# A change to a kernel

A Trainium2 kernel in raw Bass. Each change is traced through the code before it is run; then its result is given, and at the end why.

## The inputs

From the reference program:

~~~python
kernel_name = 'mk_dlrm_tower_d1_rec_r8_d1bef4'
~~~

The reference program's inputs, by name, type and shape:

~~~text
dense_ctx: float32 [2048, 16]
ids: int32 [2048, 26]
tbl_0: float32 [1250, 32]
tbl_1: float32 [1250, 32]
tbl_2: float32 [125000, 32]
tbl_3: float32 [125000, 32]
tbl_4: float32 [1000, 32]
tbl_5: float32 [1250, 32]
tbl_6: float32 [1250, 32]
tbl_7: float32 [1000, 32]
tbl_8: float32 [1250, 32]
tbl_9: float32 [1000, 32]
tbl_10: float32 [1250, 32]
tbl_11: float32 [12500, 32]
tbl_12: float32 [1250, 32]
tbl_13: float32 [12500, 32]
tbl_14: float32 [1250, 32]
tbl_15: float32 [125000, 32]
tbl_16: float32 [1250, 32]
tbl_17: float32 [1250, 32]
tbl_18: float32 [1250, 32]
tbl_19: float32 [1000, 32]
tbl_20: float32 [125000, 32]
tbl_21: float32 [12500, 32]
tbl_22: float32 [125000, 32]
tbl_23: float32 [12500, 32]
tbl_24: float32 [1000, 32]
tbl_25: float32 [1250, 32]
W_top1: float32 [272, 512]
b_top1: float32 [512]
W_top2: float32 [512, 256]
b_top2: float32 [256]
W_top3: float32 [256, 1]
L0_rec_W1: float32 [128, 26, 26]
L0_rec_b1: float32 [128]
L0_rec_W2: float32 [128, 128, 26]
L0_rec_b2: float32 [128]
~~~

## The kernel

This version passes the check below. Parts that the changes do not touch are left out, as marked.

~~~python
from contextlib import ExitStack
import concourse.bass as bass
from concourse import mybir
fp32 = mybir.dt.float32
int32 = mybir.dt.int32
bf16 = mybir.dt.bfloat16
fp32r = mybir.dt.float32r
ALU = mybir.AluOpType
ACT = mybir.ActivationFunctionType
NP = 128
B, F, K = 2048, 26, 32
H = 128
ND = 16
N1, N2 = 512, 256
TILES = B // NP
Q = NP // K
GROUPS = NP // Q
HALF = GROUPS // 2
UNIT = 2
UNITS = GROUPS // UNIT
BANK = 512
HF = F // 2
def tri(r):
    return r * (r + 1) // 2
NPAIR = tri(HF)
CONST = NPAIR
FIELD0 = 96
ROWS = FIELD0 + HF
ONE = F
TS = F + 1
LOW = 64
UPPER = CONST + 1 - LOW
SMALL = 7
TALL = 10
P28, N28 = 0, HF - 1
NU_LAST, MU_SMALL, MU_TALL = 0, 1, 1 + SMALL
P1, N1S = P28 + N28, 4
CROSS = [(0, 4), (4, 7), (7, 10), (10, 13)]
ONE_UPPER = [(1, 3), (2, 3)]
NPACK = P1 + N1S
KP = 96 + UPPER
V_ONE, V_P1 = 0, 1
V_OTHER = V_P1 + N1S
V_OWN = V_OTHER + HF
V_P28 = V_OWN + HF - SMALL
NV = V_P28 + N28
PARTS = 3
SHORTS = 10
PER_BANK = 5
MARK_UNITS = (1, 4, 6, 8, 10, 12, 14, 15)
MARK_TERMS = (6, 12, 18, 24, 30)
EARLY, AHEAD = 12, 6
def short_fields(rows):
    return sorted(range(F), key=lambda f: rows[f])[:SHORTS]
def build(nc, dense_ctx, ids, short_ids, tables, W_top1, b_top1, W_top2, b_top2, W_top3, W1, b1, W2, b2, out):
    ctx = ExitStack()
    with ctx:
        def sb(name, shape, dt=fp32):
            return ctx.enter_context(nc.sbuf_tensor(name, shape, dt))
        def sem(name):
            return ctx.enter_context(nc.semaphore(name))
        SHORT = short_fields([table.shape[0] for table in tables])
        short_rows_of = [tables[f].shape[0] for f in SHORT]
        SIZES = sorted(set(short_rows_of))
        CHUNK = max(n for n in range(1, NP + 1) if all(size % n == 0 for size in SIZES))
        CHUNKS = [size // CHUNK for size in SIZES]
        OF_SIZE = [[o for o in range(SHORTS) if short_rows_of[o] == size] for size in SIZES]
        FIRST_CHUNK = [sum(rows // CHUNK for rows in short_rows_of[:o]) for o in range(SHORTS + 1)]
        ALL_CHUNKS = FIRST_CHUNK[SHORTS]
        assert all(short_rows_of[o] <= short_rows_of[o + 1] for o in range(SHORTS - 1))
        BY_CHUNK = [min(o for o in range(SHORTS) if short_rows_of[o] > c * CHUNK) for c in range(CHUNKS[-1])]
        ONEHOT_AT = [sum(SHORTS - BY_CHUNK[d] for d in range(c)) for c in range(CHUNKS[-1] + 1)]
        BY_FIELD = sorted(SHORT)
        ROW_PARTS = [BY_FIELD[j:j + PER_BANK] for j in range(0, SHORTS, PER_BANK)]
        idx = sb("idx", [NP, TILES * F], int32)
        emb = [sb(f"emb{n}", [NP, F * K]) for n in range(2)]
        embT = [sb(f"embT{n}", [NP, GROUPS, F]) for n in range(2)]
        diag = sb("diag", [NP, GROUPS, Q, F + 1])
        PAIRS_SIZE, PACK_SIZE = 2 * HALF * 2 * ROWS, NPACK * NP
        work = sb("work", [NP, PAIRS_SIZE + PACK_SIZE])
        pairs = work[:, 0:PAIRS_SIZE].rearrange("p (n g c x) -> p n g c x", n=2, g=HALF, c=2)
# ... lines 82 to 86 left out
        top1_hi, top1_lo = (sb(f"top1_{part}", [NP, 2, N1], fp32r) for part in ("hi", "lo"))
        top1d = sb("top1d", [3 * K, N1 + N2], fp32r)
        top2_hi, top2_lo = (sb(f"top2_{part}", [NP, N1 // NP, N2], fp32r) for part in ("hi", "lo"))
        top3 = sb("top3", [NP, N2])
        b2k = sb("b2k", [NP, 1])
        denseT = sb("denseT", [3 * K, B], fp32r)
        z_hi, z_lo = (sb(f"z_{part}", [NP, 2, 2, NP], fp32r) for part in ("hi", "lo"))
        h1_hi, h1_lo = (sb(f"h1_{part}", [NP, N1], fp32r) for part in ("hi", "lo"))
# ... lines 95 to 102 left out
        T_SIZE = 2 * TS * NP
        cut = [0, 0]
        def part_of_tsum(n, size):
            cut[n] += size
            assert cut[n] <= T_SIZE
            return t_area[:, n * T_SIZE + cut[n] - size:n * T_SIZE + cut[n]]
        w2raw = part_of_tsum(0, H * F).rearrange("p (i m) -> p i m", m=F)
        w1raw = part_of_tsum(0, F * F).rearrange("p (r c) -> p r c", c=F)
        MOVED = HF * F * HF
# ... lines 112 to 125 left out
        TOP_AT = TILES * 3 * K // H
# ... lines 127 to 131 left out
        assert PACK_SIZE <= PAIRS_SIZE // 2
        last_h1_hi, last_h1_lo = (part[:, :, :, :].rearrange("p a n b -> p (a n b)") for part in (z_hi, z_lo))
        psum = ctx.enter_context(nc.psum_tensor("psum", [NP, 8, BANK], fp32))
        T_BANKS = 3
        z_ps = psum[:, 3, :]
        def h2_ps(t):
            return psum[:, 7 if isinstance(t, int) and t == TILES - 1 else 6, 0:N2]
        h1_ps = psum[:, 4:6, :].rearrange("p c (a n b) -> p (c a) n b", n=2, b=NP)
        def h1_parts(t):
            if isinstance(t, int) and t == TILES - 1:
                return last_h1_hi, last_h1_lo
            return h1_hi[:, :], h1_lo[:, :]
        def rows_ps(part):
            return psum[:, 7 - part, 0:PER_BANK * PARTS * K]
        w1_in, w2_in, b1_in, b2_in = sem("w1_in"), sem("w2_in"), sem("b1_in"), sem("b2_in")
        dense_in, top_in, top3_in = sem("dense_in"), sem("top_in"), sem("top3_in")
        idx_in = sem("idx_in")
# ... lines 149 to 170 left out
        t_full, t_out = sem("t_full"), sem("t_out")
        progress = sem("progress")
        z_full, z_out = sem("z_full"), sem("z_out")
        h1_full, h1_out = sem("h1_full"), sem("h1_out")
        top1_in, top1_ready = sem("top1_in"), sem("top1_ready")
        top2_in, top2_ready = sem("top2_in"), sem("top2_ready")
        z_lo_ready, h1_lo_ready = sem("z_lo_ready"), sem("h1_lo_ready")
        h2_full, y_ready = sem("h2_full"), sem("y_ready")
        stored = sem("stored")
        def rows_in(i, n, c):
            later = sum(f // HF == c for f in range(F) if f not in SHORT)
            return 16 * (later * i + (HF if n == 0 else later))
# ... lines 183 to 186 left out
        for j, (lo, hi) in enumerate(CROSS):
# ... lines 188 to 206 left out
        DENSE_JOBS = TILES * NP // BANK
        AFTER_W2T = DENSE_JOBS + len(w2T_jobs)
        AFTER_MOVED = AFTER_W2T + F
        AFTER_V0 = AFTER_MOVED + (JOBS_W1 + len(v_jobs)) // 2
        AFTER_V1 = AFTER_V0 + (len(v_jobs) - JOBS_W1) // 4
        PREPS = AFTER_MOVED + len(v_jobs)
        def prep_bank(n):
            return psum[:, 4 + n % 4, :]
        def marks_in(t):
            rows, layer, cross = t + 1 >= 1, t >= 3, t != 1
            return len(MARK_UNITS) + 2 * rows + layer + len(MARK_TERMS) * cross
        block = ctx.enter_context(nc.Block())
        @block.sync
        def _(eng):
            def load_ids_all(t):
                eng.dma_start(ids_all[:, :, :].rearrange("p j b -> p (j b)"),
                              short_ids[bass.ds(t, 1), :].broadcast_to([CHUNK, SHORTS * NP])).then_inc(ids_in, 16)
            by_quadrant = ids.rearrange("(g q t) f -> q g (t f)", g=GROUPS, q=Q)
            for q in range(Q):
                eng.dma_start(idx[K * q:K * q + K, :], by_quadrant[q]).then_inc(idx_in, 16)
            eng.dma_start(dense_raw.rearrange("p t c -> p (t c)"), dense_ctx.rearrange("(p t) c -> p (t c)", p=NP))\
                .then_inc(dense_in, 16)
            eng.dma_start(w1raw.rearrange("p r c -> p (r c)"), W1.rearrange("h r c -> h (r c)")).then_inc(w1_in, 16)
            eng.dma_start(w2raw.rearrange("p i m -> p (i m)"), W2.rearrange("h i m -> h (i m)")).then_inc(w2_in, 16)
            eng.wait_ge(top_zero, 1)
            for at in (0, K, 2 * K):
                eng.dma_start(top_raw[at:at + ND, 0:N1], W_top1[2 * H:2 * H + ND, :]).then_inc(top_in, 16)
                eng.dma_start(top_raw[at + ND:at + ND + 1, N1:N1 + N2], b_top2.rearrange("(o n) -> o n", o=1)).then_inc(top_in, 16)
                eng.dma_start(top_raw[at + ND:at + ND + 1, 0:N1], b_top1.rearrange("(o n) -> o n", o=1)).then_inc(top_in, 16)
            for c in range(2):
                eng.dma_start(w1p[:, c, NPAIR:NPAIR + 1], b1.rearrange("(h o) -> h o", o=1)).then_inc(b1_in, 16)
            eng.dma_start(b2k[:, :], b2.rearrange("(h o) -> h o", o=1)).then_inc(b2_in, 16)
            for size, of in enumerate(OF_SIZE):
                for j, o in enumerate(of):
                    n = CHUNKS[size]
                    eng.dma_start(raw_tables[size][:, j * n:(j + 1) * n, :].rearrange("p c k -> p (c k)"),
                                  tables[SHORT[o]].rearrange("(p c) k -> p (c k)", c=n)).then_inc(short_in[size], 16)
            eng.dma_start(top1_raw, W_top1[0:2 * H, :].rearrange("(a p) n -> p a n", p=NP)).then_inc(top1_in, 16)
            eng.dma_start(top2_raw, W_top2.rearrange("(a p) n -> p a n", p=NP)).then_inc(top2_in, 16)
            load_ids_all(1)
            eng.dma_start(top3[:, :], W_top3.rearrange("n o -> o n").broadcast_to([NP, N2])).then_inc(top3_in, 16)
            for t in range(2, TILES):
                eng.wait_ge(left_ready, t - 1)
                load_ids_all(t)
            eng.wait_ge(y_ready, TILES)
            eng.dma_start(out.rearrange("(p t) o -> p (t o)", p=NP), y[:, :]).then_inc(stored, 16)
            eng.wait_ge(stored, 16)
        LOADS_TOP = 9
        @block.gpsimd
        def _(eng):
            eng.memset(ident[:, :], 0.0).then_inc(ident_zero, 1)
            eng.wait_ge(ident_zero, 1)
            eng.affine_select(out=ident[:, :], in_=ident[:, :], compare_op=ALU.not_equal, fill=1.0, base=0,
                              pattern=[[-1, NP]], channel_multiplier=1).then_inc(ident_ready, 1)
            for size, n in enumerate(CHUNKS):
                eng.iota(first_row_int[:, size:size + 1], pattern=[[0, 1]], base=0, channel_multiplier=n).then_inc(rows_known, 1)
            def gather(t, marks):
                n = t % 2
                fields = [f for f in range(F) if f not in SHORT or t == 0]
                held = None
                for f, mark in zip(fields, marks):
                    if mark is not None and mark != held:
                        eng.wait_ge(*mark)
                        eng.nop(nofuse=True)
                        held = mark
                    eng.indirect_dma_start(
                        emb[n][:, f * K:(f + 1) * K], None, tables[f],
                        bass.IndirectOffsetOnAxis(ap=idx[:, t * F + f:t * F + f + 1], axis=0),
                    ).then_inc(gathered[n][f // HF], 16)
            eng.wait_ge(idx_in, 16 * Q)
            eng.nop(nofuse=True)
            later = F - SHORTS
            gather(0, [None] * EARLY + [(prep_full, AFTER_W2T + 2 * k + 1) for k in range(HF)]
                   + [(prep_full, AFTER_MOVED + 2 * k + 1) for k in range(F - EARLY - HF)])
            at = AFTER_MOVED + 2 * (F - EARLY - HF)
            gather(1, [(prep_full, n) for n in range(at + 1, AFTER_V1 + 1, 2)] + [(t_full, u) for u in range(2, UNITS + 1, 2)]
                   + [(prep_full, AFTER_V1 + 1)] * later)
            steps = [sum(marks_in(t) for t in range(u)) for u in range(TILES)]
            first = len(MARK_UNITS)
            for t in range(2, TILES):
                eng.wait_ge(embT_ready, 2 * (t - 1))
                lo = first if t == 2 else steps[t - 1] - later + AHEAD
                hi = steps[t - 1] + AHEAD
                marks = [(prep_full, n) for n in range(AFTER_V1 + 1, PREPS + 1)] if t == 2 else []
                count = later - len(marks)
                lo = max(lo, 0 if t == 2 else steps[t - 2] + AHEAD)
                marks += [(progress, lo + 1 + k * (hi - lo) // count) for k in range(count)]
                gather(t, marks)
            eng.wait_ge(t_full, UNITS * (TILES - 1) + UNITS // 2)
            eng.memset(last_packs[:, :, :], 0.0).then_inc(last_packs_zero, 1)
        @block.vector
        def _(eng):
# ... lines 299 to 335 left out
            def make_onehot(t):
                eng.wait_ge(ids_in, 16 * t)
                for size, of in enumerate(OF_SIZE):
                    mine = slice(of[0], of[-1] + 1)
                    last = nc.vector.tensor_scalar(ids_left[:, mine, :], ids_all[:, mine, :],
                                                   first_row[0:CHUNK, size:size + 1], None, ALU.subtract)
                last.then_inc(left_ready, 1)
                eng.wait_ge(left_ready, t)
                for c in range(CHUNKS[-1]):
                    last = nc.vector.tensor_scalar(onehot[:, ONEHOT_AT[c]:ONEHOT_AT[c + 1], :], ids_left[:, BY_CHUNK[c]:SHORTS, :],
                                                   float(c), None, ALU.is_equal)
                last.then_inc(onehot_ready, 1)
            def make_rows(t, n):
                for part, fields in enumerate(ROW_PARTS):
                    eng.wait_ge(rows_full, 2 * (t - 1) + part + 1)
                    of_field = rows_ps(part).rearrange("p (j a k) -> p j k a", a=PARTS, k=K)
                    runs = [j for j, f in enumerate(fields) if j == 0 or fields[j - 1] != f - 1] + [PER_BANK]
                    for lo, hi in zip(runs, runs[1:]):
                        last = nc.vector.tensor_reduce(
                            emb[n][:, fields[lo] * K:(fields[lo] + hi - lo) * K].rearrange("p (j k) -> p j k", k=K),
                            of_field[:, lo:hi], mybir.AxisListType.X, ALU.add)
                last.then_inc(rows_ready, 1)
# ... lines 358 to 382 left out
            def make_extra(c, own):
                eng.wait_ge(prep_out, AFTER_W2T + HF * (c + 1))
                for x in range(HF):
                    halves = moved[c][:, x, x:F, x]
                    last = nc.vector.tensor_scalar(halves, halves, 0.5, None, ALU.mult)
                last.then_inc(dve_own, 1)
                own += 1
                eng.wait_ge(dve_own, own)
                by_x = moved[c].rearrange("p x y z -> p y z x")
                for r in range(HF):
                    at = tri(r)
                    nc.vector.memset(extra[c][:, r, at + r:at + r + 1], 0.0)
                    last = nc.vector.tensor_tensor(extra[c][:, r + 1:F, at:at + r + 1], moved[c][:, r, r + 1:F, 0:r + 1],
                                                   by_x[:, r + 1:F, r, 0:r + 1], ALU.add)
                    if r:
                        last = nc.vector.tensor_copy(extra[c][:, r, at:at + r], by_x[:, r, r, 0:r])
                last.then_inc(extra_ready, 1)
                return own
# ... lines 401 to 421 left out
            def pack(t, n):
                into = packs
                if isinstance(t, int) and t == TILES - 1:
                    into = last_packs
                    eng.wait_ge(last_packs_zero, 1)
                elif not (isinstance(t, int) and t < 1):
                    eng.wait_ge(z_full, t)
                eng.wait_ge(t_out, UNITS * t + UNITS)
                for c in range(2):
                    first, second = 32 * 2 * c, 32 * (2 * c + 1)
                    own_at, other_at = c * TS + c * HF, c * TS + (1 - c) * HF
                    upper = slice(LOW, LOW + UPPER)
                    nc.vector.tensor_copy(into[first:first + UPPER, P28:P28 + N28, :],
                                          tsum[upper, n, other_at:other_at + N28, :])
                    nc.vector.tensor_copy(into[second:second + UPPER, P28 + NU_LAST, :],
                                          tsum[upper, n, other_at + N28, :])
                    nc.vector.tensor_copy(into[second:second + tri(SMALL), P28 + MU_SMALL:P28 + MU_SMALL + SMALL, :],
                                          tsum[0:tri(SMALL), n, own_at:own_at + SMALL, :])
                    nc.vector.tensor_copy(into[second:second + UPPER, P28 + MU_TALL:P28 + MU_TALL + HF - TALL, :],
                                          tsum[upper, n, own_at + TALL:own_at + HF, :])
                    quadrant, slot = ONE_UPPER[c]
                    nc.vector.tensor_copy(into[32 * quadrant:32 * quadrant + UPPER, P1 + slot, :],
                                          tsum[upper, n, c * TS + ONE, :])
                for j, (lo, hi) in enumerate(CROSS):
                    last = nc.vector.tensor_copy(into[32 * j:32 * j + HF, P1:P1 + hi - lo, :],
                                                 tsum[FIELD0:ROWS, n, HF + lo:HF + hi, :])
                last.then_inc(pieces_out, 1)
                eng.wait_ge(pieces_out, t + 1)
                for dst, src, count in ((HF, TS, HF), (SMALL, TS + HF + SMALL, HF - SMALL), (ONE, TS + ONE, 1)):
                    last = nc.vector.tensor_copy(tsum[LOW:2 * LOW, n, dst:dst + count, :],
                                                 tsum[0:LOW, n, src:src + count, :])
                last.then_inc(packs_ready, 1)
            def z_low(t, n):
                eng.wait_ge(z_out, t + 1)
                nc.vector.tensor_tensor(z_lo[:, 0, n, :], z_ps[:, 0:NP], z_hi[:, 0, n, :].bitcast(fp32), ALU.subtract)
                nc.vector.scalar_tensor_tensor(z_lo[:, 1, n, :], z_ps[:, NP:2 * NP], b2k[:, 0:1],
                                               z_hi[:, 1, n, :].bitcast(fp32), ALU.add, ALU.subtract)\
                    .then_inc(z_lo_ready, 1)
            def h1_low(t, n):
                hi, lo = h1_parts(t)
                eng.wait_ge(h1_out, t + 1)
                nc.vector.scalar_tensor_tensor(lo.rearrange("p (a b) -> p a b", b=NP), h1_ps[:, :, n, :], 0.0,
                                               hi.bitcast(fp32).rearrange("p (a b) -> p a b", b=NP),
                                               ALU.max, ALU.subtract).then_inc(h1_lo_ready, 1)
            def make_y(t):
                eng.wait_ge(h2_full, t + 1)
                nc.vector.scalar_tensor_tensor(h2_ps(t), h2_ps(t), 0.0, top3[:, :], ALU.max, ALU.mult,
                                               accum_out=y[:, bass.ds(t, 1)]).then_inc(y_ready, 1)
            def transposes(t, i, n):
                e = embT[n][:, :, :]
                for c in range(2):
                    eng.wait_ge(gathered[n][c], rows_in(i, n, c))
                    if c == 0 and not (isinstance(t, int) and t < 2):
                        eng.wait_ge(diag_ready, 2 * t - 2)
                    nc.vector.transpose(e[:, :, c * HF:(c + 1) * HF].rearrange("p g m -> p m g"),
                                        emb[n][:, c * HF * K:(c + 1) * HF * K].rearrange("p (m k) -> p m k", k=K))\
                        .then_inc(embT_ready, 1)
                eng.wait_ge(embT_ready, 2 * t + 2)
# ... lines 480 to 493 left out
            def tile(t, i, n):
                make_rows(t, n)
                eng.wait_ge(rows_ready, t)
                transposes(t, i, n)
                known = isinstance(t, int)
                make_pairs(t, n, (lambda: make_onehot(t + 1)) if not known or t + 1 < TILES else None)
                if not known or t >= 2:
                    z_low(t - 2, n)
                if not known or t >= 4:
                    make_y(t - 4)
                if not known or t >= 2:
                    pack(t - 1, 1 - n)
                if not known or t >= 3:
                    h1_low(t - 3, 1 - n)
            own = make_extra(1, own)
            transposes(0, 0, 0)
            eng.wait_ge(extra_ready, 1)
# ... lines 511 to 522 left out
                tile(t, t // 2, t % 2)
            pack(TILES - 1, 1)
            make_y(TILES - 4)
            h1_low(TILES - 3, 1)
            z_low(TILES - 2, 0)
            z_low(TILES - 1, 1)
            make_y(TILES - 3)
            for t in range(TILES - 2, TILES):
                h1_low(t, t % 2)
            for t in range(TILES - 2, TILES):
                make_y(t)
        @block.scalar
        def _(eng):
            eng.wait_ge(zero_ready, 1)
            nc.scalar.copy(diag[:, :, :, :].rearrange("p g q m -> p (g q m)"),
                           zero[:, :].broadcast_to([NP, GROUPS * Q * (F + 1)])).then_inc(diag_zero, 1)
            nc.scalar.copy(v[:, V_OWN:NV, :].rearrange("p s h -> p (s h)"), zero[:, :].broadcast_to([NP, (NV - V_OWN) * H]))\
                .then_inc(v_zero, 1)
            for n in range(DENSE_JOBS):
                eng.wait_ge(prep_full, n + 1)
                nc.scalar.copy(denseT[:, BANK * n:BANK * n + BANK], prep_bank(n)[0:3 * K, :]).then_inc(prep_out, 1)
            for n, ms in enumerate(w2T_jobs, DENSE_JOBS):
                eng.wait_ge(prep_full, n + 1)
# ... lines 546 to 552 left out
            def v_out(lo, hi):
                for n in range(lo, hi):
                    eng.wait_ge(prep_full, n + 1)
                    for a, count, row, end, at, s in v_jobs[n - AFTER_MOVED][1]:
                        last = nc.scalar.copy(v[at:at + end - row, s:s + count, :],
                                              prep_bank(n)[row:end, a * H:(a + count) * H].rearrange("p (s h) -> p s h", h=H))
                    last.then_inc(prep_out, 1)
            def fill_diag(t, n, half, quadrants=range(Q)):
                eng.wait_ge(embT_ready, 2 * t + 2)
                if not (isinstance(t, int) and t < 1):
                    eng.wait_ge(t_full, UNITS * t - UNITS + (UNITS // 2) * (half + 1))
                g = slice(HALF * half, HALF * half + HALF)
                for q in quadrants:
                    part = slice(K * q, K * q + K)
                    last = nc.scalar.copy(diag[part, g, q, 0:F],
                                          embT[n][part, g, :])
                if Q - 1 in quadrants:
                    last.then_inc(diag_ready, 1)
            def unit_out(t, n, u):
                if u == 0 and isinstance(t, int) and t == 0:
                    eng.wait_ge(extra_ready, 2)
                if u == 0 and not (isinstance(t, int) and t < 2):
                    eng.wait_ge(z_full, t - 1)
                    eng.wait_ge(packs_ready, t - 1)
                eng.wait_ge(t_full, UNITS * t + u + 1)
                columns = UNIT * Q
                src = psum[0:ROWS, u % T_BANKS, 0:columns * 2 * TS].rearrange("p (b s) -> p s b", b=columns)
                dst = tsum[0:ROWS, n, :, columns * u:columns * u + columns]
                nc.scalar.copy(dst, src).then_inc(t_out, 1)
            def z_move(t, i, n):
                if not (isinstance(i, int) and i < 1):
                    eng.wait_ge(h1_full, i)
                eng.wait_ge(z_full, t + 1)
                nc.scalar.copy(z_hi[:, 0, n, :], z_ps[:, 0:NP])
                nc.scalar.activation(z_hi[:, 1, n, :], z_ps[:, NP:2 * NP], ACT.Identity, bias=b2k[:, 0:1]).then_inc(z_out, 1)
            def h1_move(t, i, n):
                hi, _ = h1_parts(t)
                if isinstance(t, int) and t == TILES - 1:
                    eng.wait_ge(h1_lo_ready, t)
                elif not (isinstance(t, int) and t < 1):
                    eng.wait_ge(h2_full, t)
                eng.wait_ge(h1_full, i + 1)
                nc.scalar.activation(hi.rearrange("p (a b) -> p a b", b=NP), h1_ps[:, :, n, :],
                                     ACT.Relu).then_inc(h1_out, 1)
            def step(t, i, n):
                known = isinstance(t, int)
                if not known or t < TILES:
                    for u in range(UNITS // 2):
                        unit_out(t, n, u)
                if not known or 3 <= t < TILES:
                    h1_move(t - 3, i - 2 + n, 1 - n)
                if not known or t < TILES:
                    for u in range(UNITS // 2, UNITS):
                        unit_out(t, n, u)
                if known and t == 0:
                    v_out(AFTER_V1, PREPS)
                if not known or t < TILES - 1:
                    for half in range(2):
                        fill_diag(t + 1, 1 - n, half)
                if known and t == TILES - 1:
                    h1_move(t - 2, i - 1, 1)
                if not known or t >= 1:
                    z_move(t - 1, i - 1 + n, 1 - n)
            eng.wait_ge(consts_ready, 1)
            eng.wait_ge(v_zero, 1)
            v_out(AFTER_MOVED, AFTER_V0)
# ... lines 619 to 623 left out
            with eng.Fori(3, TILES // 2 - 1) as i:
                for n in range(2):
                    step(2 * i + n, i, n)
            for t in range(TILES - 2, TILES + 1):
                step(t, t // 2, t % 2)
            for n in range(2):
                h1_move(TILES - 2 + n, TILES // 2 - 1, n)
        @block.tensor
        def _(eng):
            def free_bank(n):
                if n >= 4:
                    eng.wait_ge(prep_out, n - 3)
# ... lines 636 to 677 left out
            def t_units(t, n, half):
                eng.wait_ge(pairs_ready, 2 * t + half + 1)
                eng.wait_ge(diag_ready, 2 * t + half + 1)
                for u in range(half * UNITS // 2, (half + 1) * UNITS // 2):
                    if not isinstance(t, int) or 1 <= t < TILES - 1:
                        for part, at in enumerate((9, 13) if isinstance(t, int) and t == 1 else (3, 9)):
                            if u == at:
                                short_rows(t + 1, part)
                    before = u - T_BANKS if u >= T_BANKS else max(w for w in range(UNITS) if w % T_BANKS == u) - UNITS
                    if not (isinstance(t, int) and UNITS * t + before < 0):
                        eng.wait_ge(t_out, UNITS * t + before + 1)
                    for j in range(UNIT):
                        g = UNIT * u + j
                        at = j * Q * 2 * TS
                        dst = psum[0:ROWS, u % T_BANKS, at:at + Q * 2 * TS]
                        dst = dst.rearrange("p (q s) -> p q s", q=Q)
                        for c in range(2):
                            last = nc.tensor.matmul(dst[:, :, c * TS:(c + 1) * TS], pairs[:, half, g % HALF, c, :],
                                                    diag[:, g, :, :], start=True, stop=True)
                        if j == 0 and u in MARK_UNITS:
                            last.then_inc(progress, 1)
                    last.then_inc(t_full, 1)
            def cin(t, n):
                moments, packed = tsum[:, n], last_packs if isinstance(t, int) and t == TILES - 1 else packs
                eng.wait_ge(packs_ready, t + 1)
                if isinstance(t, int) and t == 0:
                    eng.wait_ge(prep_out, PREPS)
                else:
                    eng.wait_ge(z_lo_ready, t)
                terms = [(V_ONE, moments, ONE, 2 * LOW)] + [(V_P1 + a, packed, P1 + a, KP) for a in range(N1S)]
                for a, (s, src, slot, rows) in enumerate(terms):
                    nc.tensor.matmul(z_ps[:, 0:NP], v[0:rows, s, :], src[0:rows, slot, :],
                                     start=(a == 0), stop=(a == len(terms) - 1))
                terms = [(V_OTHER + nu, moments, HF + nu, 2 * LOW) for nu in range(HF)]
                terms += [(V_OWN + mu - SMALL, moments, mu, 2 * LOW) for mu in range(SMALL, HF)]
                terms += [(V_P28 + a, packed, P28 + a, KP) for a in range(N28)]
                for a, (s, src, slot, rows) in enumerate(terms):
                    last = nc.tensor.matmul(z_ps[:, NP:2 * NP], v[0:rows, s, :], src[0:rows, slot, :],
                                            start=(a == 0), stop=(a == len(terms) - 1))
                    if a + 1 + N1S in MARK_TERMS:
                        last.then_inc(progress, 1)
                last.then_inc(z_full, 1)
            def short_rows(t, part):
                eng.wait_ge(onehot_ready, t)
                if isinstance(t, int) and t == 1:
                    eng.wait_ge(prep_out, PREPS)
                else:
                    eng.wait_ge(rows_ready, t - 1)
                    if part == 1 and not (isinstance(t, int) and t < 5):
                        eng.wait_ge(y_ready, t - 4)
                for j, f in enumerate(ROW_PARTS[part]):
                    o = SHORT.index(f)
                    chunks = short_rows_of[o] // CHUNK
                    for c in range(chunks):
                        last = nc.tensor.matmul(rows_ps(part)[:, j * PARTS * K:(j + 1) * PARTS * K],
                                                onehot[:, ONEHOT_AT[c] + o - BY_CHUNK[c], :],
                                                table_parts[:, FIRST_CHUNK[o] + c].rearrange("p a k -> p (a k)"),
                                                start=(c == 0), stop=(c == chunks - 1))
                        if j == PER_BANK - 1 and c == chunks - 2:
                            last.then_inc(progress, 1)
                last.then_inc(rows_full, 1)
            def layer1(i):
                if isinstance(i, int) and i == 0:
                    eng.wait_ge(top1_ready, 1)
                else:
                    eng.wait_ge(h1_lo_ready, 2 * i)
                eng.wait_ge(z_out, 2 * i + 2)
                for a in range(N1 // NP):
                    dst = h1_ps[:, a, :, :].rearrange("p n b -> p (n b)")
                    cols = slice(a * NP, (a + 1) * NP)
                    nc.tensor.matmul(dst, top1d[:, cols], denseT[:, bass.ts(i, 2 * NP)], start=True, stop=False)
                    for top1, z in ((top1_hi, z_hi), (top1_lo, z_hi), (top1_hi, z_lo)):
                        if a == 0 and z is z_lo:
                            eng.wait_ge(z_lo_ready, 2 * i + 2)
                        for s in range(2):
                            last = nc.tensor.matmul(dst, top1[:, s, cols], z[:, s, :, :].rearrange("p n b -> p (n b)"),
                                                    start=False, stop=(z is z_lo and s == 1))
                last.then_inc(h1_full, 1)
            def layer2(t, n):
                hi, lo = h1_parts(t)
                eng.wait_ge(h1_out, t + 1)
                if isinstance(t, int) and t == 0:
                    eng.wait_ge(top2_ready, 1)
                elif isinstance(t, int) and t == TILES - 1:
                    eng.wait_ge(rows_ready, TILES - 1)
                else:
                    eng.wait_ge(y_ready, t)
                if not (isinstance(t, int) and t + 4 >= TILES):
                    eng.wait_ge(rows_ready, t + 4)
                dst = h2_ps(t)
                nc.tensor.matmul(dst, denseT[:, 0:NP], top1d[:, N1:N1 + N2], start=True, stop=False)
                for h1, top2 in ((hi, top2_hi), (hi, top2_lo), (lo, top2_hi)):
                    if h1 is lo:
                        eng.wait_ge(h1_lo_ready, t + 1)
                    for s in range(N1 // NP):
                        last = nc.tensor.matmul(dst, h1[:, s * NP:(s + 1) * NP], top2[:, s, :], start=False,
                                                stop=(h1 is lo and s == N1 // NP - 1))
                        if h1 is lo and s == N1 // NP - 2:
                            last.then_inc(progress, 1)
                last.then_inc(h2_full, 1)
            def step(t, i, n):
                known = isinstance(t, int)
                if not known or t < TILES:
                    t_units(t, n, 0)
                if n == 1 and (not known or t >= 3):
                    layer1(i - 1)
                if not known or t < TILES:
                    t_units(t, n, 1)
                if not known or 3 <= t < TILES:
                    layer2(t - 3, 1 - n)
                if not known or t >= 2:
                    cin(t - 1, 1 - n)
            eng.wait_ge(consts_ready, 1)
# ... lines 791 to 800 left out
            with eng.Fori(2, TILES // 2 - 1) as i:
                for n in range(2):
                    step(2 * i + n, i, n)
            for t in range(TILES - 2, TILES + 1):
                step(t, t // 2, t % 2)
            layer2(TILES - 3, 1)
            layer1(TILES // 2 - 1)
            for n in range(2):
                layer2(TILES - 2 + n, n)
def kernel(**inputs):
    import numpy as np
    import concourse.bacc as bacc
    from concourse.bass_utils import run_bass_kernel_spmd
    nc = bacc.Bacc("TRN2", target_bir_lowering=False, num_devices=1, dynamic_dma_scratch_size=4096)
    arrays = {}
    def dram(name):
        a = np.ascontiguousarray(inputs[name])
        arrays[f"in_{name}"] = a
        return nc.dram_tensor(f"in_{name}", a.shape, mybir.dt.from_np(a.dtype), kind="ExternalInput").ap()
    out = nc.dram_tensor("out_y", (B, 1), fp32, kind="ExternalOutput").ap()
    rows = [inputs[f"tbl_{f}"].shape[0] for f in range(F)]
    by_tile = np.asarray(inputs["ids"])[:, short_fields(rows)].reshape(GROUPS, Q, TILES, SHORTS)
    inputs["short_ids"] = by_tile.transpose(2, 3, 1, 0).reshape(TILES, SHORTS * NP)
    build(nc, dram("dense_ctx"), dram("ids"), dram("short_ids"), [dram(f"tbl_{f}") for f in range(F)],
          dram("W_top1"), dram("b_top1"), dram("W_top2"), dram("b_top2"), dram("W_top3"),
          dram("L0_rec_W1"), dram("L0_rec_b1"), dram("L0_rec_W2"), dram("L0_rec_b2"), out)
    r = run_bass_kernel_spmd(nc, [arrays], core_ids=[0])
    return r.results[0]["out_y"]
~~~

## The check

Each version is built for the chip and then run in the instruction-level simulator with its race detector on. The run must end, and the outputs must be finite and agree with the reference within bounds. A version can fail by a data race, a semaphore race, a deadlock, NaN or inf, wrong values, a read of memory that it has not written, or a refusal by the build. The simulator fills memory that was never written with NaN and refuses most reads of bytes that still belong to an earlier tile.

## Change 1, to the kernel above

~~~diff
--- before.py
+++ after.py
@@ -16,8 +16,9 @@
 Q = NP // K
 GROUPS = NP // Q
 HALF = GROUPS // 2
-UNIT = 2
-UNITS = GROUPS // UNIT
+SIDES = 2
+UNIT = 4
+UNITS = GROUPS // UNIT * SIDES
 BANK = 512
 HF = F // 2
 def tri(r):
@@ -47,8 +48,8 @@
 PARTS = 3
 SHORTS = 10
 PER_BANK = 5
-MARK_UNITS = (1, 4, 6, 8, 10, 12, 14, 15)
-MARK_TERMS = (6, 12, 18, 24, 30)
+MARK_PHASES = (0, 2, 3, 5, 6, 7)
+MARK_TERMS = (5, 11, 17, 23, 29, 34)
 EARLY, AHEAD = 12, 6
 def short_fields(rows):
     return sorted(range(F), key=lambda f: rows[f])[:SHORTS]
@@ -132,11 +133,13 @@
         assert PACK_SIZE <= PAIRS_SIZE // 2
         last_h1_hi, last_h1_lo = (part[:, :, :, :].rearrange("p a n b -> p (a n b)") for part in (z_hi, z_lo))
         psum = ctx.enter_context(nc.psum_tensor("psum", [NP, 8, BANK], fp32))
-        T_BANKS = 3
-        z_ps = psum[:, 3, :]
+        T_BANKS = 4
+        def z_ps(t):
+            return psum[:, 1 if isinstance(t, int) and t == TILES - 1 else 5, :]
         def h2_ps(t):
             return psum[:, 7 if isinstance(t, int) and t == TILES - 1 else 6, 0:N2]
-        h1_ps = psum[:, 4:6, :].rearrange("p c (a n b) -> p (c a) n b", n=2, b=NP)
+        def h1_ps(t):
+            return psum[:, 0 if isinstance(t, int) and t == TILES - 1 else 4, :].rearrange("p (a b) -> p a b", b=NP)
         def h1_parts(t):
             if isinstance(t, int) and t == TILES - 1:
                 return last_h1_hi, last_h1_lo
@@ -213,17 +216,15 @@
         def prep_bank(n):
             return psum[:, 4 + n % 4, :]
         def marks_in(t):
-            rows, layer, cross = t + 1 >= 1, t >= 3, t != 1
-            return len(MARK_UNITS) + 2 * rows + layer + len(MARK_TERMS) * cross
+            layers, cross = t >= 3, t != 1
+            return len(MARK_PHASES) + 2 + 2 * layers + len(MARK_TERMS) * cross
         block = ctx.enter_context(nc.Block())
         @block.sync
         def _(eng):
             def load_ids_all(t):
                 eng.dma_start(ids_all[:, :, :].rearrange("p j b -> p (j b)"),
                               short_ids[bass.ds(t, 1), :].broadcast_to([CHUNK, SHORTS * NP])).then_inc(ids_in, 16)
-            by_quadrant = ids.rearrange("(g q t) f -> q g (t f)", g=GROUPS, q=Q)
-            for q in range(Q):
-                eng.dma_start(idx[K * q:K * q + K, :], by_quadrant[q]).then_inc(idx_in, 16)
+            eng.dma_start(idx[:, :], ids).then_inc(idx_in, 16)
             eng.dma_start(dense_raw.rearrange("p t c -> p (t c)"), dense_ctx.rearrange("(p t) c -> p (t c)", p=NP))\
                 .then_inc(dense_in, 16)
             eng.dma_start(w1raw.rearrange("p r c -> p (r c)"), W1.rearrange("h r c -> h (r c)")).then_inc(w1_in, 16)
@@ -273,7 +274,7 @@
                         emb[n][:, f * K:(f + 1) * K], None, tables[f],
                         bass.IndirectOffsetOnAxis(ap=idx[:, t * F + f:t * F + f + 1], axis=0),
                     ).then_inc(gathered[n][f // HF], 16)
-            eng.wait_ge(idx_in, 16 * Q)
+            eng.wait_ge(idx_in, 16)
             eng.nop(nofuse=True)
             later = F - SHORTS
             gather(0, [None] * EARLY + [(prep_full, AFTER_W2T + 2 * k + 1) for k in range(HF)]
@@ -282,7 +283,7 @@
             gather(1, [(prep_full, n) for n in range(at + 1, AFTER_V1 + 1, 2)] + [(t_full, u) for u in range(2, UNITS + 1, 2)]
                    + [(prep_full, AFTER_V1 + 1)] * later)
             steps = [sum(marks_in(t) for t in range(u)) for u in range(TILES)]
-            first = len(MARK_UNITS)
+            first = len(MARK_PHASES)
             for t in range(2, TILES):
                 eng.wait_ge(embT_ready, 2 * (t - 1))
                 lo = first if t == 2 else steps[t - 1] - later + AHEAD
@@ -453,14 +454,14 @@
                 last.then_inc(packs_ready, 1)
             def z_low(t, n):
                 eng.wait_ge(z_out, t + 1)
-                nc.vector.tensor_tensor(z_lo[:, 0, n, :], z_ps[:, 0:NP], z_hi[:, 0, n, :].bitcast(fp32), ALU.subtract)
-                nc.vector.scalar_tensor_tensor(z_lo[:, 1, n, :], z_ps[:, NP:2 * NP], b2k[:, 0:1],
+                nc.vector.tensor_tensor(z_lo[:, 0, n, :], z_ps(t)[:, 0:NP], z_hi[:, 0, n, :].bitcast(fp32), ALU.subtract)
+                nc.vector.scalar_tensor_tensor(z_lo[:, 1, n, :], z_ps(t)[:, NP:2 * NP], b2k[:, 0:1],
                                                z_hi[:, 1, n, :].bitcast(fp32), ALU.add, ALU.subtract)\
                     .then_inc(z_lo_ready, 1)
-            def h1_low(t, n):
+            def h1_low(t):
                 hi, lo = h1_parts(t)
                 eng.wait_ge(h1_out, t + 1)
-                nc.vector.scalar_tensor_tensor(lo.rearrange("p (a b) -> p a b", b=NP), h1_ps[:, :, n, :], 0.0,
+                nc.vector.scalar_tensor_tensor(lo.rearrange("p (a b) -> p a b", b=NP), h1_ps(t), 0.0,
                                                hi.bitcast(fp32).rearrange("p (a b) -> p a b", b=NP),
                                                ALU.max, ALU.subtract).then_inc(h1_lo_ready, 1)
             def make_y(t):
@@ -504,7 +505,7 @@
                 if not known or t >= 2:
                     pack(t - 1, 1 - n)
                 if not known or t >= 3:
-                    h1_low(t - 3, 1 - n)
+                    h1_low(t - 3)
             own = make_extra(1, own)
             transposes(0, 0, 0)
             eng.wait_ge(extra_ready, 1)
@@ -523,12 +524,12 @@
                 tile(t, t // 2, t % 2)
             pack(TILES - 1, 1)
             make_y(TILES - 4)
-            h1_low(TILES - 3, 1)
             z_low(TILES - 2, 0)
+            h1_low(TILES - 3)
             z_low(TILES - 1, 1)
             make_y(TILES - 3)
             for t in range(TILES - 2, TILES):
-                h1_low(t, t % 2)
+                h1_low(t)
             for t in range(TILES - 2, TILES):
                 make_y(t)
         @block.scalar
@@ -575,32 +576,30 @@
                     eng.wait_ge(z_full, t - 1)
                     eng.wait_ge(packs_ready, t - 1)
                 eng.wait_ge(t_full, UNITS * t + u + 1)
-                columns = UNIT * Q
+                columns = UNIT * SIDES
                 src = psum[0:ROWS, u % T_BANKS, 0:columns * 2 * TS].rearrange("p (b s) -> p s b", b=columns)
                 dst = tsum[0:ROWS, n, :, columns * u:columns * u + columns]
                 nc.scalar.copy(dst, src).then_inc(t_out, 1)
-            def z_move(t, i, n):
-                if not (isinstance(i, int) and i < 1):
-                    eng.wait_ge(h1_full, i)
+            def z_move(t, n):
+                if not (isinstance(t, int) and t < 2):
+                    eng.wait_ge(h1_full, t - 1)
                 eng.wait_ge(z_full, t + 1)
-                nc.scalar.copy(z_hi[:, 0, n, :], z_ps[:, 0:NP])
-                nc.scalar.activation(z_hi[:, 1, n, :], z_ps[:, NP:2 * NP], ACT.Identity, bias=b2k[:, 0:1]).then_inc(z_out, 1)
-            def h1_move(t, i, n):
+                nc.scalar.copy(z_hi[:, 0, n, :], z_ps(t)[:, 0:NP])
+                nc.scalar.activation(z_hi[:, 1, n, :], z_ps(t)[:, NP:2 * NP], ACT.Identity, bias=b2k[:, 0:1])\
+                    .then_inc(z_out, 1)
+            def h1_move(t):
                 hi, _ = h1_parts(t)
-                if isinstance(t, int) and t == TILES - 1:
-                    eng.wait_ge(h1_lo_ready, t)
-                elif not (isinstance(t, int) and t < 1):
+                if not (isinstance(t, int) and (t < 1 or t == TILES - 1)):
                     eng.wait_ge(h2_full, t)
-                eng.wait_ge(h1_full, i + 1)
-                nc.scalar.activation(hi.rearrange("p (a b) -> p a b", b=NP), h1_ps[:, :, n, :],
-                                     ACT.Relu).then_inc(h1_out, 1)
+                eng.wait_ge(h1_full, t + 1)
+                nc.scalar.activation(hi.rearrange("p (a b) -> p a b", b=NP), h1_ps(t), ACT.Relu).then_inc(h1_out, 1)
             def step(t, i, n):
                 known = isinstance(t, int)
                 if not known or t < TILES:
                     for u in range(UNITS // 2):
                         unit_out(t, n, u)
                 if not known or 3 <= t < TILES:
-                    h1_move(t - 3, i - 2 + n, 1 - n)
+                    h1_move(t - 3)
                 if not known or t < TILES:
                     for u in range(UNITS // 2, UNITS):
                         unit_out(t, n, u)
@@ -609,10 +608,8 @@
                 if not known or t < TILES - 1:
                     for half in range(2):
                         fill_diag(t + 1, 1 - n, half)
-                if known and t == TILES - 1:
-                    h1_move(t - 2, i - 1, 1)
                 if not known or t >= 1:
-                    z_move(t - 1, i - 1 + n, 1 - n)
+                    z_move(t - 1, 1 - n)
             eng.wait_ge(consts_ready, 1)
             eng.wait_ge(v_zero, 1)
             v_out(AFTER_MOVED, AFTER_V0)
@@ -624,10 +621,12 @@
             with eng.Fori(3, TILES // 2 - 1) as i:
                 for n in range(2):
                     step(2 * i + n, i, n)
-            for t in range(TILES - 2, TILES + 1):
+            for t in range(TILES - 2, TILES):
                 step(t, t // 2, t % 2)
-            for n in range(2):
-                h1_move(TILES - 2 + n, TILES // 2 - 1, n)
+            h1_move(TILES - 3)
+            z_move(TILES - 1, 1)
+            for t in range(TILES - 2, TILES):
+                h1_move(t)
         @block.tensor
         def _(eng):
             def free_bank(n):
@@ -678,41 +677,46 @@
             def t_units(t, n, half):
                 eng.wait_ge(pairs_ready, 2 * t + half + 1)
                 eng.wait_ge(diag_ready, 2 * t + half + 1)
-                for u in range(half * UNITS // 2, (half + 1) * UNITS // 2):
+                phases = UNITS // SIDES
+                for v in range(half * phases // 2, (half + 1) * phases // 2):
                     if not isinstance(t, int) or 1 <= t < TILES - 1:
-                        for part, at in enumerate((9, 13) if isinstance(t, int) and t == 1 else (3, 9)):
-                            if u == at:
+                        for part, at in enumerate((5, 6) if isinstance(t, int) and t == 1 else (2, 5)):
+                            if v == at:
                                 short_rows(t + 1, part)
-                    before = u - T_BANKS if u >= T_BANKS else max(w for w in range(UNITS) if w % T_BANKS == u) - UNITS
-                    if not (isinstance(t, int) and UNITS * t + before < 0):
-                        eng.wait_ge(t_out, UNITS * t + before + 1)
+                    if not (isinstance(t, int) and UNITS * t + SIDES * v < T_BANKS):
+                        eng.wait_ge(t_out, UNITS * t + SIDES * (v + 1) - T_BANKS)
+                    eng.nop(nofuse=True)
                     for j in range(UNIT):
-                        g = UNIT * u + j
-                        at = j * Q * 2 * TS
-                        dst = psum[0:ROWS, u % T_BANKS, at:at + Q * 2 * TS]
-                        dst = dst.rearrange("p (q s) -> p q s", q=Q)
+                        g = UNIT * v + j
+                        at = j * SIDES * 2 * TS
                         for c in range(2):
-                            last = nc.tensor.matmul(dst[:, :, c * TS:(c + 1) * TS], pairs[:, half, g % HALF, c, :],
-                                                    diag[:, g, :, :], start=True, stop=True)
-                        if j == 0 and u in MARK_UNITS:
+                            for side in range(SIDES):
+                                part, quarters = slice(LOW * side, LOW * side + LOW), slice(SIDES * side, SIDES * side + SIDES)
+                                for rows in (slice(0, LOW), slice(LOW, ROWS)):
+                                    dst = psum[rows, (SIDES * v + side) % T_BANKS, at:at + SIDES * 2 * TS]
+                                    dst = dst.rearrange("p (q s) -> p q s", q=SIDES)[:, :, c * TS:(c + 1) * TS]
+                                    last = nc.tensor.matmul(dst, pairs[part, half, g % HALF, c, rows],
+                                                            diag[part, g, quarters, :], start=True, stop=True)
+                                if j == UNIT - 1 and c == 1:
+                                    last.then_inc(t_full, 1)
+                        if j == 0 and v in MARK_PHASES:
                             last.then_inc(progress, 1)
-                    last.then_inc(t_full, 1)
             def cin(t, n):
                 moments, packed = tsum[:, n], last_packs if isinstance(t, int) and t == TILES - 1 else packs
                 eng.wait_ge(packs_ready, t + 1)
                 if isinstance(t, int) and t == 0:
                     eng.wait_ge(prep_out, PREPS)
-                else:
+                elif not (isinstance(t, int) and t == TILES - 1):
                     eng.wait_ge(z_lo_ready, t)
                 terms = [(V_ONE, moments, ONE, 2 * LOW)] + [(V_P1 + a, packed, P1 + a, KP) for a in range(N1S)]
                 for a, (s, src, slot, rows) in enumerate(terms):
-                    nc.tensor.matmul(z_ps[:, 0:NP], v[0:rows, s, :], src[0:rows, slot, :],
+                    nc.tensor.matmul(z_ps(t)[:, 0:NP], v[0:rows, s, :], src[0:rows, slot, :],
                                      start=(a == 0), stop=(a == len(terms) - 1))
                 terms = [(V_OTHER + nu, moments, HF + nu, 2 * LOW) for nu in range(HF)]
                 terms += [(V_OWN + mu - SMALL, moments, mu, 2 * LOW) for mu in range(SMALL, HF)]
                 terms += [(V_P28 + a, packed, P28 + a, KP) for a in range(N28)]
                 for a, (s, src, slot, rows) in enumerate(terms):
-                    last = nc.tensor.matmul(z_ps[:, NP:2 * NP], v[0:rows, s, :], src[0:rows, slot, :],
+                    last = nc.tensor.matmul(z_ps(t)[:, NP:2 * NP], v[0:rows, s, :], src[0:rows, slot, :],
                                             start=(a == 0), stop=(a == len(terms) - 1))
                     if a + 1 + N1S in MARK_TERMS:
                         last.then_inc(progress, 1)
@@ -736,24 +740,26 @@
                         if j == PER_BANK - 1 and c == chunks - 2:
                             last.then_inc(progress, 1)
                 last.then_inc(rows_full, 1)
-            def layer1(i):
-                if isinstance(i, int) and i == 0:
+            def layer1(t, n):
+                if isinstance(t, int) and t == 0:
                     eng.wait_ge(top1_ready, 1)
-                else:
-                    eng.wait_ge(h1_lo_ready, 2 * i)
-                eng.wait_ge(z_out, 2 * i + 2)
+                elif not (isinstance(t, int) and t == TILES - 1):
+                    eng.wait_ge(h1_lo_ready, t)
+                eng.wait_ge(z_out, t + 1)
                 for a in range(N1 // NP):
-                    dst = h1_ps[:, a, :, :].rearrange("p n b -> p (n b)")
+                    dst = h1_ps(t)[:, a, :]
                     cols = slice(a * NP, (a + 1) * NP)
-                    nc.tensor.matmul(dst, top1d[:, cols], denseT[:, bass.ts(i, 2 * NP)], start=True, stop=False)
+                    nc.tensor.matmul(dst, top1d[:, cols], denseT[:, bass.ts(t, NP)], start=True, stop=False)
                     for top1, z in ((top1_hi, z_hi), (top1_lo, z_hi), (top1_hi, z_lo)):
                         if a == 0 and z is z_lo:
-                            eng.wait_ge(z_lo_ready, 2 * i + 2)
+                            eng.wait_ge(z_lo_ready, t + 1)
                         for s in range(2):
-                            last = nc.tensor.matmul(dst, top1[:, s, cols], z[:, s, :, :].rearrange("p n b -> p (n b)"),
+                            last = nc.tensor.matmul(dst, top1[:, s, cols], z[:, s, n, :],
                                                     start=False, stop=(z is z_lo and s == 1))
+                    if a == 2:
+                        last.then_inc(progress, 1)
                 last.then_inc(h1_full, 1)
-            def layer2(t, n):
+            def layer2(t):
                 hi, lo = h1_parts(t)
                 eng.wait_ge(h1_out, t + 1)
                 if isinstance(t, int) and t == 0:
@@ -777,14 +783,12 @@
                 last.then_inc(h2_full, 1)
             def step(t, i, n):
                 known = isinstance(t, int)
-                if not known or t < TILES:
-                    t_units(t, n, 0)
-                if n == 1 and (not known or t >= 3):
-                    layer1(i - 1)
-                if not known or t < TILES:
-                    t_units(t, n, 1)
-                if not known or 3 <= t < TILES:
-                    layer2(t - 3, 1 - n)
+                t_units(t, n, 0)
+                if not known or t >= 3:
+                    layer1(t - 3, 1 - n)
+                t_units(t, n, 1)
+                if not known or t >= 3:
+                    layer2(t - 3)
                 if not known or t >= 2:
                     cin(t - 1, 1 - n)
             eng.wait_ge(consts_ready, 1)
@@ -801,12 +805,15 @@
             with eng.Fori(2, TILES // 2 - 1) as i:
                 for n in range(2):
                     step(2 * i + n, i, n)
-            for t in range(TILES - 2, TILES + 1):
+            for t in range(TILES - 2, TILES):
                 step(t, t // 2, t % 2)
-            layer2(TILES - 3, 1)
-            layer1(TILES // 2 - 1)
+            layer1(TILES - 3, 1)
+            cin(TILES - 1, 1)
+            layer2(TILES - 3)
             for n in range(2):
-                layer2(TILES - 2 + n, n)
+                layer1(TILES - 2 + n, n)
+            for n in range(2):
+                layer2(TILES - 2 + n)
 def kernel(**inputs):
     import numpy as np
     import concourse.bacc as bacc
@@ -819,8 +826,9 @@
         return nc.dram_tensor(f"in_{name}", a.shape, mybir.dt.from_np(a.dtype), kind="ExternalInput").ap()
     out = nc.dram_tensor("out_y", (B, 1), fp32, kind="ExternalOutput").ap()
     rows = [inputs[f"tbl_{f}"].shape[0] for f in range(F)]
-    by_tile = np.asarray(inputs["ids"])[:, short_fields(rows)].reshape(GROUPS, Q, TILES, SHORTS)
-    inputs["short_ids"] = by_tile.transpose(2, 3, 1, 0).reshape(TILES, SHORTS * NP)
+    by_tile = np.asarray(inputs["ids"]).reshape(GROUPS // UNIT, SIDES, UNIT, Q // SIDES, TILES, F).transpose(1, 3, 0, 2, 4, 5)
+    inputs["ids"] = by_tile.reshape(NP, TILES * F)
+    inputs["short_ids"] = by_tile.reshape(NP, TILES, F)[:, :, short_fields(rows)].transpose(1, 2, 0).reshape(TILES, SHORTS * NP)
     build(nc, dram("dense_ctx"), dram("ids"), dram("short_ids"), [dram(f"tbl_{f}") for f in range(F)],
           dram("W_top1"), dram("b_top1"), dram("W_top2"), dram("b_top2"), dram("W_top3"),
           dram("L0_rec_W1"), dram("L0_rec_b1"), dram("L0_rec_W2"), dram("L0_rec_b2"), out)
~~~

### Trace

1. Hunks in order.
- Constants: `SIDES = 2`, `UNIT = 4`, `UNITS = GROUPS // UNIT * SIDES`. `MARK_PHASES` has 6 entries and `MARK_TERMS` 6.
- PSUM: `T_BANKS = 4` (banks 0-3). `z_ps(t)` is bank 5, and bank 1 for the last tile. `h1_ps(t)` is bank 4, and bank 0 for the last tile.
- `marks_in`: new sum for `progress`.
- `idx`: one DMA, wait 16. gpsimd: `first` is now `len(MARK_PHASES)`.
- Vector: `z_low`, `h1_low` and the tail order.
- Scalar: `unit_out` columns, `z_move`, `h1_move`, tail.
- Tensor: `t_units` split by side, `cin`, per-tile `layer1`, `layer2`, `step`, tail.
- Host: `ids` and `short_ids` reordered.

2. Numbers. K=32, Q=4, GROUPS=32, TILES=16, HALF=16, TS=27, ROWS=109. UNITS = 32//4*2 = 16, as before (32//2). Columns per unit are 4*2 = 8, also as before. Left-out waits that use `UNITS` keep their values. A unit takes 8*54 = 432 fp32 columns, within one 512-column bank.

3. Does the sample order hold? Host: `reshape(8, 2, 4, 2, TILES, F).transpose(1, 3, 0, 2, 4, 5)` puts batch index (v, side, j, q', t) at partition 64*side + 32*q' + 4*v + j. That is quadrant q = 2*side+q' and group g = 4v+j, as `g = UNIT * v + j` and `quarters` expect. `unit_out` writes unit u=2v+side to columns 8u..8u+8, in order 2j+q', so the column is 16v+8side+2j+q', which is exactly batch index // 16. `out` and `dense_ctx` use "(p t)", so they match. `short_ids` is the same partition order as `idx`, transposed to (tile, field, partition). `dram("ids")` is [128, 416], equal to `idx`. The order closes.

4. Are the split matmuls complete and legal? Side 0 contracts partitions 0-63, side 1 64-127. `diag` is block diagonal by quadrant: `fill_diag` writes only `diag[part, g, q, 0:F]` and the blocks of the other quadrants are zeroed by `diag_zero`, so dropping the other side loses only zero products. Moving is [64,2,27]; dst is `[rows, 2, 27]` after the slice. Stationary is 64 or 45 columns. Output partitions start at 0 or 64 and operands at 0 or 64, which are legal tile positions. Each matmul has start and stop, so clearing bits harms no open group.

5. Do different row tiles meet in one bank? The Trainium skill's PSUM page says different row tiles must not write one bank at the same time. The bank is `(SIDES * v + side) % T_BANKS`: phase 0 uses 0 and 1, phase 1 uses 2 and 3, phase 2 uses 0 and 1. Parity equals side, so banks 0 and 2 only ever take side 0, and 1 and 3 only side 1, in these units. The two row slices are column tiles of one row tile, in disjoint partitions, which that page allows. Full-height matmuls go to banks 4-7 until the last tile.

6. Is a bank free when refilled? Phase v waits `t_out` >= 16t+2(v+1)-4. For t=0, v=2: 2, so units 0 and 1 are out. For t=1, v=0: 14, so units 12 and 13 are out, whose banks are 0 and 1. For t=15, v=7: 252, units 12 and 13. The skip covers 2v<4 at t=0. The `nop` holds all the phase's matmuls behind the wait. Closed.

7. Does `t_full` count whole units? It sits on the second row slice of j=3, c=1, for side 0 then side 1. The TensorE page of the Trainium skill states that matmuls complete in program order, tiles included, so the unit's earlier matmuls are done. ACT reads bank 2v while PE writes 2v+1: distinct banks. `fill_diag` and the `last_packs` memset wait at 8-unit steps; 8 units are phases 0-3, groups 0-15, one half. Good.

8. z bank. `cin(t)` waits `z_lo_ready` t, so `z_low(t-1)`, the last reader of bank 5, is done; `z_low` waits `z_out`, so ACT and DVE reads do not collide. `cin(15)` skips it and writes bank 1: `packs_ready` 16 follows `pack(15)`, which waits `t_out` 256, so bank 1 has been read out. `cin(0)` waits all of `prep_out`, freeing prep bank 5; `layer1(0)` follows through `z_out` 1, freeing bank 4.

9. h1 bank. `layer1(t)` waits `h1_lo_ready` t: bank 4's DVE and ACT reads of t-1 are over. `layer1(15)` uses bank 0, free through `z_out` 16 -> `cin(15)` -> `t_out` 256. Hence the removed `h1_lo_ready` wait in `h1_move(15)`: ACT reads bank 0 while `h1_low(14)` reads bank 4. Its target aliases `z_hi`; `h1_full` 16 covers both layer1 reads, and `layer1(15)` waited `z_lo_ready` 16, covering `z_low(15)`.

10. SBUF reuse of z. `z_move(t)` waits `h1_full` t-1, i.e. `layer1(t-2)`, the last reader of that parity; `layer1` itself waited for `z_low(t-2)`. `z_lo` follows through `z_out`. `h1_hi` is guarded by `h2_full` t. `denseT[:, bass.ts(t, NP)]` is the same half of the former two-tile slice.

11. Can `progress` stall gathers? Tile marks: phases 6, short rows 2, layer1 one (a=2) and layer2 one from t=3, `cin` 6. `a+1+N1S` runs 5..35, so 5 and 34 both exist and 34 is not the last term. Thus `steps[1]`=14, `steps[2]`=22, `steps[3]`=36, then +16. Gather(4) ends at 42: step 3's marks are v0, rows, v2, v3, layer1, rows, so the sixth is `short_rows(4,1)`. That waits for `make_onehot(4)` and `make_y` of tile 3 or earlier, nothing from gather(4). Gather(3) ends at 28, step 2's v=5; gather(2) at no more than 20, in step 1. All are reachable. The first PE steps are left out, so the 14 of step 0 is not confirmed there; `marks_in(0)` charges the same kinds as before.

12. Deadlock in a middle step t. `layer1(t-3)` needs `h1_low(t-4)` and `z_low(t-3)` of DVE tile t-1, and `z_move(t-3)` of ACT step t-2. ACT's `h1_move(t-3)` needs that layer1, and PE reaches it because phases 0-3 wait at most for unit 3. `layer2(t-3)` waits `rows_ready` t+1, after tile t, whose `h1_low(t-3)` needs only that `h1_move`. `cin(t-1)` needs `pack(t-1)` of tile t. No cycle.

13. Tail. PE: layer1(13), cin(15), layer2(13), layer1(14), layer1(15), layer2(14), layer2(15). ACT: z_move(14), h1_move(13), z_move(15), h1_move(14), h1_move(15). DVE: pack(15), make_y(12), z_low(14), h1_low(13), z_low(15), make_y(13), h1_low(14), h1_low(15), make_y(14), make_y(15). layer1(13) needs h1_low(12) of tile 15; layer2(13) needs make_y(12) and h1_low(13); h1_move(14) needs layer2(13) and layer1(14), which needs h1_low(13) and z_low(14). z_low(15) needs cin(15), issued before layer2(13). Each link points backward. Finishes.

14. Weighing: no fault found. The riskiest access is the pair of row tiles running together; the parity in `(SIDES * v + side) % T_BANKS` closes it. What remains is the left-out first steps, which call `step`, `t_units` and `cin` with unchanged signatures as far as the printed lines show. The forecast is a pass.

Verdict before the run: it passes the check (chance of passing: 87 in 100).

### Result

The version passed the check. It also gave the right result on a Trainium2 chip.

## Why change 1 passed

A near version deadlocked:

~~~text
DeadlockException: Deadlock detected!
simulate(): machine quiescent with 6 timeline(s) still parked — deadlock:
  Core 0: PL waits for PE, PE waits for DVE, DVE waits for PL.
  The program has branches, so an instruction said to be still to come may never run.
  Core 0: PL is stuck at I-1178 (EventSemaphore, just before kernel.py:273): progress (Sem141) is 169 and must be >= 170. PE I-5069 (Matmult, kernel.py:698) adds 1 on each pass of its loop, and PE is stuck in that loop at I-5055; 68 more instructions would add to it.
[cut]
~~~

From that version to this one:

~~~diff
--- before.py
+++ after.py
@@ -50,5 +50,5 @@
 PER_BANK = 5
 MARK_PHASES = (0, 2, 3, 5, 6, 7)
-MARK_TERMS = (4, 10, 16, 22, 28, 34)
+MARK_TERMS = (5, 11, 17, 23, 29, 34)
 EARLY, AHEAD = 12, 6
 def short_fields(rows):
~~~

The place where it could most easily have broken is bookkeeping. `marks_in` charges `len(MARK_TERMS) * cross`, six marks per charged `cin`, and Pool's gather waits are computed from that sum. `cin` adds a mark only where `a + 1 + N1S in MARK_TERMS`. With `N1S` = 4 and 13 + 6 + 12 = 31 terms, that expression runs from 5 to 35. The line `MARK_TERMS = (5, 11, 17, 23, 29, 34)` lies wholly inside, so six are charged and six are made.

The near version lists 4 first, which no `a` reaches: five are made for six charged. The message fits. The plan gives steps[11] = 164 and steps[12] = 180. Eleven `cin` calls charged up to step 11 lose eleven marks, so `progress` ends that step at 180 - 11 = 169. Gather 12's last wait is 164 + `AHEAD` = 170. PE at step 12 likely stands at `pairs_ready`, DVE at the gathered rows of tile 12, and Pool at `progress`, the printed ring. Gather 11 needed 154 and had exactly 164 - 10 = 154. The deciding rule is from the code: marks charged must equal marks made, up to the slack.

The trace in hindsight. The forecast was right. Step 11 decided it: it recounted 5 to 35 and saw that both 5 and 34 occur; the near run shows the cost of missing one.

Step 6 is false in "252, units 12 and 13": 252 copies end at local unit 11 of tile 15, so the units are 10 and 11, the earlier users of banks 2 and 3 that phase 7 fills. The conclusion stands.

Step 11 also names a wait that is not there: for an integer t of 4, `if part == 1 and not (isinstance(t, int) and t < 5)` skips `y_ready`, so `short_rows(4, 1)` waits for `onehot_ready` 4 and `rows_ready` 3, and for no `make_y`. Neither comes from gather(4), so that conclusion stands too.

Step 4 rested on left-out lines for column `F` of `diag`, which `fill_diag` does not write. Step 11 left step 0's 14 marks open, and step 14 the first PE steps. The pass settles these doubts for the simulator; the correct chip result supports the row-tile argument of step 5.

To carry over. When waits are computed from a planned count of semaphore increments, check that every listed mark value is actually reached by the loop that increments, and multiply any shortfall over all tiles against the slack, since a loss of one per tile may block only many tiles later.
